# A change to a kernel

A Trainium2 kernel in raw Bass. Each change is traced through the code before it is run; then its result is given, and at the end why.

## The inputs

From the reference program:

~~~python
kernel_name = 'mk_gnn_resnorm_d2_gnn_r8_6b7390'
~~~

The reference program's inputs, by name, type and shape:

~~~text
x: float32 [1250, 512]
src: int32 [21250]
dst: int32 [21250]
edge_weight: float32 [21250]
node_vec1: float32 [1250, 1]
L0_gnn_f_w1: float32 [64, 16]
L0_gnn_f_b1: float32 [16]
L0_gnn_f_w2: float32 [16, 16]
L0_gnn_f_b2: float32 [16]
L0_gnn_s1_w: float32 [4, 16, 512]
L0_gnn_s1_b: float32 [4, 512]
L0_gnn_b1_w: float32 [4, 16, 512]
L0_gnn_b1_b: float32 [4, 512]
L0_gnn_wq: float32 [4, 512, 512]
L0_gnn_bq: float32 [4, 512]
L0_gnn_wk: float32 [4, 512, 512]
L0_gnn_bk: float32 [4, 512]
L0_gnn_wv: float32 [4, 512, 512]
L0_gnn_bv: float32 [4, 512]
L0_gnn_wo: float32 [4, 512, 512]
L0_gnn_bo: float32 [4, 512]
L0_gnn_s2_w: float32 [4, 16, 512]
L0_gnn_s2_b: float32 [4, 512]
L0_gnn_b2_w: float32 [4, 16, 512]
L0_gnn_b2_b: float32 [4, 512]
L0_gnn_m_w1: float32 [4, 512, 512]
L0_gnn_m_b1: float32 [4, 512]
L0_gnn_m_w2: float32 [4, 512, 512]
L0_gnn_m_b2: float32 [4, 512]
L1_gnn_weight: float32 [512, 512]
~~~

## The kernel

This version passes the check below. Parts that the changes do not touch are left out, as marked.

~~~python
# ... lines 1 to 4 stand in the diff
ALU = mybir.AluOpType
ACT = mybir.ActivationFunctionType
AX = mybir.AxisListType
F32 = mybir.dt.float32
F32R = mybir.dt.float32r
BF16 = mybir.dt.bfloat16
F16 = mybir.dt.float16
I32 = mybir.dt.int32
P = 128
N = 1250
NT = -(-N // P)
NP = NT * P
LAST = N - (NT - 1) * P
D = 512
KT = D // P
H = 4
DH = D // H
LAYERS = 4
# ... lines 23 to 25 left out
SCALE = float(DH) ** -0.5
ABSENT = -1e30
E = 21250
GK = 3
GE = GK * P
NG = -(-E // GE)
# ... lines 32 to 45 left out
AHEAD_PIECES = KT + 2
S1, S2, B1, B2, BV = range(5)
KINDS, CKINDS = 5, 4
BIAS_ROWS = 3 * LAYERS * KT
BIG = 3.0e38
# ... lines 51 to 69 stand in the diff
ACT_GROUPS = tuple(j for j in range(8) if j != DVE_GROUP)
TWO_PI = 6.283185307179586
TURN = (6.28125, 2029.0 / 2 ** 20, TWO_PI - 6.28125 - 2029.0 / 2 ** 20)
# ... lines 73 to 83 left out
LBUFS = 4
assert H * NT % LBUFS == 0
QKO = KT
MLP1 = QKO + 3 * H
MLP2 = MLP1 + KT
JOBS_AT = {1: ("v0",), 2: ("v1",), 3: ("v2",), 4: ("qk0",), 5: ("qk1",), 6: ("v3",), 7: ("v4",), 8: ("qk2", "v5"),
           9: ("qk3", "v6", "qk4", "v7")}
# ... lines 91 to 94 left out
PER = dict(
# ... lines 96 to 99 left out
    scores_ready=H * NT, masked=H * NT, exped=H * NT, recip_ready=H * NT,
# ... lines 101 to 105 left out
    piece_hi=4 * H + 2 * KT, piece_split=4 * H + 2 * KT, pads_zero=3,
    bias_cur=1,
)
def build(nc, T, out):
    ctx = ExitStack()
    with ctx:
        def sb(name, shape, dt, c=ctx):
            return c.enter_context(nc.sbuf_tensor(name, shape, dt))
        def sem(name):
            return ctx.enter_context(nc.semaphore(name))
        w_dram = nc.dram_tensor("w_table", [NT, P, N], F32).ap()
        l_dram = nc.dram_tensor("l_table", [NT, P, N], F32).ap()
# ... lines 118 to 122 left out
        bias_all = sb("bias_all", [P, 3, LAYERS, KT], F32)
# ... lines 124 to 142 left out
        with ExitStack() as prep:
            row_raw = sb("row_raw", [KINDS + CKINDS * C16, LAYERS * D], F32, prep)
            row_part = [sb("row_part0", [KINDS + CKINDS * C16, LAYERS * D], BF16, prep)]
# ... lines 146 to 150 left out
        with ExitStack() as prep:
# ... lines 152 to 155 left out
            hcond = sb("hcond", [C16, NP], F32, prep)
        x = sb("x", [P, NT, D], F32)
        with ExitStack() as fin:
# ... lines 159 to 165 stand in the diff
            mw_lo = [sb("mw1_lo", [P, KT, D], F32R, mlp)]
        with ExitStack() as fin:
            res = sb("res", [P, 2, D], F32, fin)
            lw_hi = sb("lw_hi", [P, KT, D], F32R, fin)
            lw_lo = sb("lw_lo", [P, KT, D], F32R, fin)
        q_hi = sb("q_hi", [P, NP], F32R)
        q_lo = sb("q_lo", [P, NP], F32R)
        k_hi = sb("k_hi", [P, NP], F32R)
        k_lo = sb("k_lo", [P, NP], F32R)
# ... lines 175 to 180 left out
        rest_of_counts = sb("rest_of_counts", [P, GAP], F32)
        yT = sb("yT", [P, NT, 2, KT, P], F32R)
        with ExitStack() as prep:
            rest_of_weights = sb("rest_of_weights", [P, V_HEAD], F32, prep)
            with ExitStack() as load:
                iota_i = sb("iota_i", [P, NP], I32, load)
# ... lines 187 to 190 left out
            with ExitStack() as full:
                oh_src = sb("oh_src", [P, P], BF16, full)
                oh_dst = sb("oh_dst", [P, 4, N], BF16, full)
            onehot = sb("onehot", [P, SBUFS, GK, NP], BF16, prep)
# ... lines 195 to 216 left out
        with ExitStack() as prep:
            row_part += [sb(f"row_part{i}", [KINDS + CKINDS * C16, LAYERS * D], BF16, prep) for i in (1, 2)]
            bias_rows = sb("bias_rows", [BIAS_ROWS, P], F32, prep)
# ... lines 220 to 226 left out
        with ExitStack() as prep:
# ... lines 228 to 230 left out
            iota_h = sb("iota_h", [P, NP], F16, prep)
            dist = sb("dist", [P, 2, NP], F16, prep)
# ... lines 233 to 235 left out
        prob = sb("prob", [P, 3, NP], F32)
        ps = ctx.enter_context(nc.psum_tensor("ps", [P, 8 * 512], F32))
        def bank(b, lo=0, hi=512):
            return ps[:, b * 512 + lo:b * 512 + hi]
        S = {name: sem(name) for name in PER}
        piece_in = [sem(f"piece_in{i}") for i in range(2)]
        first_in = [sem(f"first_in{i}") for i in range(AHEAD_PIECES)]
        stacks1_in, stacks2_in, bo_in, b2_in = sem("stacks1_in"), sem("stacks2_in"), sem("bo_in"), sem("b2_in")
        noise_in, f_in, bias_in, x_in, src_in, weight_in, dst_in = (
            sem(n) for n in ("noise_in", "f_in", "bias_in", "x_in", "src_in", "weight_in", "dst_in"))
        pre_set, rows_in, rchain, row_parts, stack_out, stack_set, ones_set = (
            sem(n) for n in ("pre_set", "rows_in", "rchain", "row_parts", "stack_out", "stack_set", "ones_set"))
        pchain, dchain, f_set, sin_ready, emb_ready, hraw, hsilu = (
            sem(n) for n in ("pchain", "dchain", "f_set", "sin_ready", "emb_ready", "hraw", "hsilu"))
        cond_raw, cond_hi, cond_parts, cond_turned, cstack_set, iota_set, iota_cast = (
            sem(n) for n in ("cond_raw", "cond_hi", "cond_parts", "cond_turned", "cstack_set", "iota_set", "iota_cast"))
        zero_source, zero_dma, zero_pool, zero_act = (sem(n) for n in ("zero_source", "zero_dma", "zero_pool", "zero_act"))
        src_cast, off_made, dst_cast, edges_turned, bias_turned, bias_copied, eplan = (
            sem(n) for n in ("src_cast", "off_made", "dst_cast", "edges_turned", "bias_turned", "bias_copied", "eplan"))
# ... lines 255 to 265 stand in the diff
        fvar, x0_bn = sem("fvar"), sem("x0_bn")
        pool_passed, dve_passed, act_passed = sem("pool_passed"), sem("dve_passed"), sem("act_passed")
        z_ready, z_hi_done, z_split, pad_zero = (sem(n) for n in ("z_ready", "z_hi_done", "z_split", "pad_zero"))
        wt_in = [sem(f"wt_in{i}") for i in range(3)]
        wt_turned, wt_hi_done, wt_split, agg_ready, agg_added, res_ready = (sem(n) for n in ("wt_turned", "wt_hi_done", "wt_split", "agg_ready", "agg_added", "res_ready"))
        stored = [sem(f"stored{i}") for i in range(2)]
# ... lines 272 to 278 left out
        def wo_bank(h, t):
            return {NT - 4: 2, NT - 3: 3, NT - 2: 4}.get(t, 7) if h == H - 1 else 7
# ... lines 281 to 286 left out
        NCHUNKS = ((0, 512), (512, HALF), (HALF, HALF + 512), (HALF + 512, NP))
# ... lines 288 to 294 left out
        def pieces(h, g, r):
            if h == H - 1 and g == GROUPS - 1:
                return {0: [MLP1], 1: [MLP1 + 1], 3: [MLP1 + 2]}.get(r, [])
            if r == 1 and g == 0:
                return []
            if r == 3 and g == 0:
                return [QKO + 3 * h + 2]
# ... lines 302 to 307 stand in the diff
            raw = piece[:, n % 2, :]
            if n < QKO:
                return raw, wv_hi[:, n, :], wv_lo[:, n, :]
            if n >= MLP1:
                which, t = divmod(n - MLP1, KT)
                return raw, mw_hi[which][:, t, :], mw_lo[which][:, t, :]
            what = (n - QKO) % 3
            if what == 2:
                return raw, wo_hi[:], wo_lo[:]
            return raw.rearrange("p (t n) -> p t n", t=KT), wqk_hi[:, what], wqk_lo[:, what]
# ... lines 318 to 323 left out
        def _(sp):
# ... lines 325 to 328 left out
                sp.dma_start(dst[FULL_G:NG, 0:TAIL_E], src[rows:E].rearrange("(o e) -> o e", o=1)).then_inc(loaded, 16)
            sp.dma_start(dst_i[FULL_G:NG, TAIL_E:GE],
                         T["dst"][E - (GE - TAIL_E):E].rearrange("(o e) -> o e", o=1)).then_inc(dst_in, 16)
# ... lines 332 to 344 stand in the diff
            for s in S.values():
# ... lines 346 to 351 stand in the diff
            for k, name in enumerate(("s1_w", "s2_w", "b1_w", "b2_w")):
                rows = slice(KINDS + k * C16, KINDS + (k + 1) * C16)
                sp.dma_start(row_raw[rows, :].rearrange("j (l d) -> j l d", l=LAYERS),
# ... lines 355 to 359 left out
            for i, (lo, hi) in enumerate(((0, HALF), (HALF, N))):
# ... lines 361 to 381 left out
            def load_b2(l):
                sp.wait_ge(S["bo_added"], START + l * PER["bo_added"] + NT)
                sp.dma_start(bo_rows[:], T["L0_gnn_m_b2"][bass.ds(l, 1), :].broadcast_to([P, D])).then_inc(b2_in, 16)
            def piece_rows(l, n):
                if QKO <= n < MLP1:
                    h, what = divmod(n - QKO, 3)
# ... lines 388 to 391 left out
                name, t = ("L0_gnn_wv", n) if n < QKO else (("L0_gnn_m_w1", n - MLP1) if n < MLP2 else ("L0_gnn_m_w2", n - MLP2))
                return T[name][bass.ds(l, 1), t * P:(t + 1) * P, :].rearrange("o p n -> p (o n)")
            def load_piece(l, n):
                sp.wait_ge(S["piece_split"], START + l * PER["piece_split"] + n - 1)
                dst = piece[:, n % 2, :]
                if QKO <= n < MLP1 and (n - QKO) % 3 < 2:
                    dst = dst.rearrange("p (t n) -> p t n", t=KT)
                sp.dma_start(dst, piece_rows(l, n)).then_inc(piece_in[n % 2], 16)
            sp.wait_ge(zero_dma, 16 * (len(ZERO_BY_DMA) + 2))
# ... lines 401 to 403 left out
            for n in range(AHEAD_PIECES):
                sp.dma_start(first_raw(n), piece_rows(0, n)).then_inc(first_in[n], 16)
# ... lines 406 to 408 left out
            sp.dma_start(x[0:LAST, NT - 1, :], T["x"][(NT - 1) * P:N, :]).then_inc(x_in, 16)
            def store_weights(i):
                lo, hi = W_PARTS[i]
                sp.dma_start(w_dram[lo:hi].rearrange("t p n -> p t n"), CW[:, 1, lo:hi, :]).then_inc(w_stored[i], 16)
            sp.wait_ge(tables_done, 1)
# ... lines 414 to 449 stand in the diff
                        load_piece(l + 1, n)
                    sp.wait_ge(S["b2_added"], START + l * PER["b2_added"] + NT)
                    load_bo(l + 1)
            for l in range(LAYERS):
                layer(l, l < LAYERS - 1)
            sp.wait_ge(S["masked"], START + LAYERS * PER["masked"])
            for i in range(LBUFS):
                sp.wait_ge(l_in[i], 16 * (LAYERS * H * NT // LBUFS + 1))
            sp.dma_start(x0[:, 0:NT - 1, :], T["x"][0:(NT - 1) * P, :].rearrange("(t p) d -> p t d", p=P)).then_inc(x0_in, 16)
            sp.dma_start(x0[0:LAST, NT - 1, :], T["x"][(NT - 1) * P:N, :]).then_inc(x0_in, 16)
            sp.wait_ge(S["o_ready"], START + LAYERS * PER["o_ready"])
            sp.dma_start(lw_raw[:], T["L1_gnn_weight"].rearrange("(t p) d -> p t d", p=P)).then_inc(lw_in, 16)
            sp.wait_ge(pad_zero, 1)
            for j in range(NT):
                if j >= 3:
                    sp.wait_ge(wt_turned, 3 * (j - 2))
                sp.dma_start(prob[:, j % 3, 0:N], w_dram[j]).then_inc(wt_in[j % 3], 16)
# ... lines 467 to 473 left out
        def _(pool):
# ... lines 475 to 477 left out
            pool.iota(iota_i[:], [[1, NP]], base=0, channel_multiplier=0).then_inc(iota_set, 1)
# ... lines 479 to 481 left out
            for half_, t in ZERO_BY_POOL:
                pool.memset(CW[:, half_, t, :], 0.0).then_inc(zero_pool, 1)
# ... lines 484 to 493 left out
            pool.memset(sin_a[:, N - HALF:HALF], 0.0).then_inc(f_set, 1)
# ... lines 495 to 497 left out
            def link(m):
                link_n[0] += 1
                m.then_inc(pchain, 1)
                pool.wait_ge(pchain, link_n[0])
# ... lines 502 to 507 stand in the diff
                link(pool.tensor_tensor(c32[:, 1], c32[:, 0], cparts[:, :, 0, :], ALU.subtract))
                pool.tensor_copy(cparts[:, :, 3, :], c32[:, 1]).then_inc(cond_parts, 1)
                link(pool.tensor_copy(cparts[:, :, 4, :], c32[:, 1]))
                pool.wait_ge(cond_parts, 1)
                link(pool.tensor_tensor(c32[:, 1], c32[:, 1], cparts[:, :, 3, :], ALU.subtract))
# ... lines 513 to 518 left out
            def weigh(c, lo, hi):
                for part in range(3):
# ... lines 521 to 523 left out
                    m = pool.tensor_tensor(o, oh, wp.unsqueeze(3).to_broadcast([P, hi - lo, GK, WIN]), ALU.mult)
# ... lines 525 to 529 left out
            for c in range(NCH):
# ... lines 531 to 535 left out
                for work in between.get(c, ()):
                    work()
            pool.wait_ge(bias_copied, 1)
            def layer(l, ahead):
                def wait(name, n):
                    pool.wait_ge(S[name], START + l * PER[name] + n)
                def settled():
                    pool.sem_inc(pool_passed, 1)
# ... lines 544 to 547 left out
                    pool.tensor_scalar(rs[:, i:i + 1], mv[:, i, 1:2], EPS, None, ALU.add).then_inc(S["var_eps"], 1)
                    wait("var_eps", n + 1)
                    pool.tensor_tensor(rs[:, i:i + 1], rs[:, i:i + 1], half[:], ALU.pow).then_inc(S["rstd_ready"], 1)
# ... lines 551 to 556 stand in the diff
                    pool.tensor_tensor(x[:, t, :], x[:, t, :], bo_rows[:], ALU.add).then_inc(S["bo_added"], 1)
                def add_b2(t):
                    wait("centered", NT + t + 1)
                    pool.tensor_tensor(x[:, t, :], x[:, t, :], bo_rows[:], ALU.add).then_inc(S["b2_added"], 1)
                def h_rest(c, half_):
                    wait("h_relu", 2 * c + half_ + 1)
                    pool.tensor_tensor(hT_lo[:, c % 2, 2 * half_:2 * half_ + 2, :], h32[:, half_],
                                       hT_hi[:, c % 2, 2 * half_:2 * half_ + 2, :].bitcast(F32), ALU.subtract)\
# ... lines 565 to 568 left out
                pool.tensor_copy(bias[:], bias_all[:, :, bass.ds(l, 1), :].rearrange("p k o t -> p k (o t)")).then_inc(S["bias_cur"], 1)
                for t in range(NT - 1 if l else 0, NT):
                    rsqrt(t)
                    if l == 0 and t == EARLY_STATS - 1:
                        pool.wait_ge(tables_done, 1)
# ... lines 574 to 581 stand in the diff
                pool.wait_ge(bo_in, l * 16 + 16)
                for t in range(NT):
                    add_bo(t)
# ... lines 585 to 614 left out
            for l in range(LAYERS):
                layer(l, l < LAYERS - 1)
            pool.wait_ge(S["m2_ready"], START + LAYERS * NT)
            pool.memset(prob[:, :, N:NP], 0.0).then_inc(pad_zero, 1)
# ... lines 619 to 625 left out
        def _(act):
            act.wait_ge(iota_set, 1)
            for t in ZERO_BY_ACT:
                act.activation(CW[:, 0, t, :], nil[:].to_broadcast([P, N]), ACT.Copy).then_inc(zero_act, 1)
                if t == 0:
                    act.wait_ge(iota_set, 3)
                    act.activation(iota_h[:], iota_i[:], ACT.Copy).then_inc(iota_cast, 1)
                    act.wait_ge(src_in, 32)
                    act.activation(ef[:, 0, :], src_i[:], ACT.Copy).then_inc(src_cast, 1)
                    act.wait_ge(dst_in, 48)
                    act.activation(ef[:, 2, :], dst_i[:], ACT.Copy).then_inc(dst_cast, 1)
            act.wait_ge(iota_cast, 1)
            def distance(group, q):
                act.activation(dist[:, q % 2, :], iota_h[:], ACT.Abs, bias=eT[:, 0, GK - 1, group:group + 1], scale=-1.0)\
# ... lines 640 to 647 stand in the diff
                else:
                    act.wait_ge(rchain, i)
                act.activation(row_part[i][:], row_raw[:], ACT.Copy).then_inc(row_parts, 1)
# ... lines 651 to 657 stand in the diff
            def silu(i):
                lo, hi = NCHUNKS[i]
                act.wait_ge(hraw, i + 1)
                act.activation(hcond[:, lo:hi], ps[0:C16, (6 + i % 2) * 512:(6 + i % 2) * 512 + hi - lo], ACT.Silu, bias=f_b1[:, 0:1])\
                   .then_inc(hsilu, 1)
            def cond_copy():
                act.wait_ge(cond_raw, 1)
                raw = bank(7, 0, NT * C16).rearrange("p (t c) -> p t c", c=C16)
                act.activation(c32[:, 0], raw, ACT.Copy).then_inc(cond_hi, 1)
                act.activation(cparts[:, :, 0:3, :], raw.unsqueeze(2).to_broadcast([P, NT, 3, C16]), ACT.Copy).then_inc(cond_hi, 1)
            def cond_stack():
                act.wait_ge(cond_turned, 1)
                for b, lo, hi in ((6, 0, 8 * P), (7, 8 * P, NP)):
                    act.activation(cstack[0:SLOTS * C16, lo:hi], bank(b).bitcast(BF16)[0:SLOTS * C16, 0:hi - lo], ACT.Copy)\
                       .then_inc(cstack_set, 1)
            between = {6: (biases,), 8: (lambda: row_hi(0),), 13: (sines,), 17: (lambda: silu(0), lambda: silu(1)), 21: (lambda: row_hi(1),),
                       23: (lambda: silu(2), lambda: silu(3)), 28: (cond_copy,), 31: (lambda: row_hi(2),), 39: (cond_stack,),
                       **{44 + 2 * n: (lambda n=n: first_hi(n),) for n in range(AHEAD_PIECES)}}
            act.wait_ge(eplan, 2)
            flag = act.value_load(grow_i[0:1, NG:NG + 1], min_val=0, max_val=1)
            for n in range(NG):
                for work in between.get(n, ()):
# ... lines 680 to 682 left out
                with act.If(flag < 1):
# ... lines 684 to 686 left out
                    act.wait_ge(a_onehot, START + q)
                    if n + 1 < NG:
                        distance(n + 1 if (n + 1) % UNROLL_G != DVE_GROUP else n + 2, q + 1)
                    act.wait_ge(a_dist, START + q + 1)
                    act.wait_ge(e_sum, START + n - AHEAD)
                    act.activation(onehot[:, n % SBUFS, GK - 1, :], dist[:, q % 2, :], ACT.Relu, bias=1.0, scale=-1.0)\
                       .then_inc(a_onehot, 1)
            act.wait_ge(tables_done, 1)
# ... lines 695 to 697 left out
            def log_counts(n):
                t = L_ORDER[n]
                act.activation(CW[:, 0, t, :], CW[:, 0, t, :], ACT.Ln, bias=tiny[:], scale=2.0).then_inc(log_made, 1)
            def layer(l, ahead):
                def wait(name, n):
                    act.wait_ge(S[name], START + l * PER[name] + n)
                def y_hi_(n, after=0):
                    t = n % NT
                    wait("y_turned", after * PER["y_turned"] + n + 1)
                    if l == 0 and n < NT and not after:
                        weights_stored(t)
                    act.activation(y_tile(t)[0], bank(5 + n % 2).rearrange("p (k c) -> p k c", k=KT),
                                   ACT.Copy).then_inc(S["y_hi"], 1)
                def qk_hi_(h, c):
                    wait("qk_ready", GROUPS * h + c + 1)
                    if l == 0 and h == 0:
                        for i in QK_STORES.get(c, ()):
                            act.wait_ge(l_stored[i], 16 * L_STORES[i])
# ... lines 716 to 720 left out
                def v_hi_(t):
# ... lines 722 to 724 left out
                    act.activation(v_hi[:, t, :], bank(job_bank(f"v{t}")), ACT.Copy).then_inc(S["v_hi"], 1)
                def exp(i):
                    wait("masked", i + 1)
# ... lines 728 to 737 stand in the diff
                    if h == H - 1 and g == GROUPS - 1:
                        if r < 2:
                            wait("o_part", r + 1)
# ... lines 741 to 745 left out
                    act.activation(o, i, ACT.Copy).then_inc(S["pt_hi"], 1)
                def o_hi_(h, g):
                    wait("o_ready", GROUPS * h + g + 1)
                    wait("wo_ready", NT * h + 2 * g)
                    act.activation(oT_hi[:], bank(7, 0, PAIR), ACT.Copy).then_inc(S["o_hi"], 1)
# ... lines 751 to 762 left out
                def piece_hi(n, after=0):
                    if n < QKO or n >= MLP2:
                        wait("o_ready", H * GROUPS)
                    elif n >= MLP1:
                        wait("masked", H * NT)
                    elif (n - QKO) % 3 < 2:
                        wait("qk_ready", GROUPS * ((n - QKO) // 3 + after * H))
                    else:
# ... lines 771 to 777 stand in the diff
                    else:
                        qk_hi_(0, int(name[2:]))
                wait("m2_ready", 0)
                wait("bias_cur", 1)
                for t in range(1, NT):
                    if t > 1:
                        y_hi_(t)
                    for name in JOBS_AT.get(t, ()):
                        job_hi(name)
                    if l == 0:
                        for n in ACT_L_AT.get(t, ()):
                            log_counts(n)
# ... lines 790 to 793 left out
                for h in range(H):
                    for g in range(GROUPS):
# ... lines 796 to 801 left out
                        for r in range(5):
# ... lines 803 to 809 left out
                            for n in pieces(h, g, r):
                                piece_hi(n)
# ... lines 812 to 817 left out
                piece_hi(MLP2 - 1)
                y_hi_(NT + 1)
                o_hi_(H - 1, GROUPS - 1)
                for n in range(2):
                    piece_hi(MLP2 + n)
                for c in range(GROUPS):
# ... lines 824 to 829 left out
                    if c == 0:
                        for n in range(2, KT):
                            piece_hi(MLP2 + n)
                    elif ahead and c < GROUPS - 1:
                        piece_hi(2 * c - 2, 1)
                        piece_hi(2 * c - 1, 1)
# ... lines 836 to 838 left out
            for n in range(2):
                for i in ((0, 1, 2), (3,))[n]:
                    log_counts(i)
# ... lines 842 to 847 stand in the diff
                act.wait_ge(lw_turned, t + 1)
                act.activation(lw_hi[:, t, :], bank(5 + t % 2), ACT.Copy).then_inc(lw_hi_done, 1)
            for t in range(NT):
                act.wait_ge(x1_turned, t + 1)
                act.activation(y_tile(t)[0], bank(5 + t % 2).rearrange("p (k c) -> p k c", k=KT), ACT.Copy)\
                   .then_inc(x1_hi, 1)
                if t:
                    act.wait_ge(z_ready, t)
                    act.activation(z_hi[:, t - 1, :], bank(3 + (t - 1) % 2), ACT.Copy).then_inc(z_hi_done, 1)
            act.wait_ge(z_ready, NT)
            act.activation(z_hi[:, NT - 1, :], bank(3 + (NT - 1) % 2), ACT.Copy).then_inc(z_hi_done, 1)
            for j in range(NT):
                for r, (lo, hi) in enumerate(WT_ROUNDS):
# ... lines 861 to 864 left out
                    act.activation(WT_hi[:, j % 2, lo:hi, :], bank(5 + n % 2, 0, (hi - lo) * P).rearrange("p (k c) -> p k c", c=P),
                                   ACT.Copy).then_inc(wt_hi_done, 1)
        @block.vector
        def _(dve):
            dve.memset(ef[:, 3, :], 0.0).then_inc(pre_set, 1)
            dve.memset(CW[:, 1, ZERO_SOURCE, :], 0.0).then_inc(zero_source, 1)
# ... lines 871 to 876 left out
            def link(m):
                link_n[0] += 1
                m.then_inc(dchain, 1)
                dve.wait_ge(dchain, link_n[0])
            dve.wait_ge(dst_cast, 1)
            link(dve.tensor_reduce(gcol[:, 0:1], ef[:, 2, :], AX.X, ALU.min))
            link(dve.tensor_scalar(gcol[:, 0:1], gcol[:, 0:1], float(N - WIN), None, ALU.min))
            dve.tensor_scalar(ef[:, 1, :], ef[:, 2, :], gcol[:, 0:1], None, ALU.subtract).then_inc(off_made, 1)
# ... lines 885 to 909 left out
            def window(c, first):
                off = eT[:, 1, :, first].rearrange("p b g -> p g b")
# ... lines 912 to 927 left out
            dve.wait_ge(zero_dma, 16 * (len(ZERO_BY_DMA) + 2))
            def first_stats(t):
                dve.bn_stats(bn[:, t % 2, :], x[:, t, :]).then_inc(S["bn_done"], 1)
                dve.wait_ge(S["bn_done"], START + t + 1)
                dve.bn_aggr(mv[:, t, :], bn[:, t % 2, :]).then_inc(S["stats_ready"], 1)
            def groups(i):
                for j in range(UNROLL_G):
                    dve.wait_ge(e_sum, START + i * UNROLL_G + j + 1)
# ... lines 936 to 944 left out
                    dve.wait_ge(e_count, START + i * UNROLL_G + j)
# ... lines 946 to 974 left out
            def row_rest(i):
                dve.wait_ge(row_parts, i + 1)
                dve.tensor_tensor(row_raw[:], row_raw[:], row_part[i][:], ALU.subtract).then_inc(rchain, 1)
# ... lines 978 to 982 left out
            for i in range(NG // UNROLL_G - 1):
                for work in between.get(i, ()):
# ... lines 985 to 989 left out
            with dve.If(flag < 1):
                groups(NG // UNROLL_G - 1)
                dve.wait_ge(e_chain, START + 3 * NG)
                dve.wait_ge(e_count, START + NG)
            with dve.Else():
                with dve.Fori(0, NT) as s:
                    with dve.Fori(0, NG) as g:
                        for b in range(GK):
                            step = s * NG * GK + g * GK + b
                            dve.wait_ge(g_chain, START + 3 * step)
                            dve.tensor_scalar(oh_src[:], iota_h[:, bass.ds(s * P, P)], eT[:, 0, b, bass.ds(g, 1)],
                                              None, ALU.is_equal)
                            dve.tensor_scalar(oh_dst[:, 0, :], iota_h[:, 0:N], eT[:, 2, b, bass.ds(g, 1)],
                                              None, ALU.is_equal).then_inc(g_chain, 1)
                            dve.wait_ge(g_chain, START + 3 * step + 1)
                            for part in range(3):
                                m = dve.tensor_tensor(oh_dst[:, 1 + part, :], oh_dst[:, 0, :],
                                                      wpart[:, part, bass.ds(g, 1), b].to_broadcast([P, N]), ALU.mult)
                            m.then_inc(g_onehot, 1)
                            dve.wait_ge(g_sum, step + 1)
                            for k in range(2):
                                dst = CW[:, k, bass.ds(s, 1), :].rearrange("p o n -> p (o n)")
# ... lines 1012 to 1023 stand in the diff
                def rows_of(n):
                    if n < NT:
                        return y1[:, n % 3, :], 2 * (n % 2)
                    return y2[:, n % 2, :], 0
                def center(n):
# ... lines 1029 to 1036 left out
                    dve.scalar_tensor_tensor(out=y, in0=x[:, n % NT, :], scalar=mv[:, n, 0:1], in1=bank(b),
                                             op0=ALU.subtract, op1=ALU.mult).then_inc(S["centered"], 1)
                def norm(n):
# ... lines 1040 to 1042 left out
                    dve.scalar_tensor_tensor(out=y, in0=y, scalar=rs[:, n:n + 1], in1=bank(b + 1),
                                             op0=ALU.mult, op1=ALU.add).then_inc(S["y_ready"], 1)
                def y_lo_(n):
                    wait("y_hi", n + 1)
                    dve.tensor_tensor(y_tile(n % NT)[1], bank(5 + n % 2).rearrange("p (k c) -> p k c", k=KT),
                                      y_tile(n % NT)[0].bitcast(F32), ALU.subtract).then_inc(S["y_split"], 1)
                return wait, center, norm, y_lo_
            def layer(l, ahead):
                wait, center, norm, y_lo_ = normed(l)
                def settled():
                    dve.sem_inc(dve_passed, 1)
# ... lines 1054 to 1065 left out
                def qk_lo_(h, c):
                    wait("qk_hi", GROUPS * h + c + 1)
                    b, at = qk_bank(h, c), 0
                    for i, first_col, end in QK_PARTS[c]:
                        cols = slice(first_col, end)
                        m = dve.scalar_tensor_tensor(out=(q_lo, k_lo)[i][:, cols], in0=bank(b, at, at + end - first_col),
                                                     scalar=bias[:, i, h:h + 1], in1=(q_hi, k_hi)[i][:, cols].bitcast(F32),
                                                     op0=ALU.add, op1=ALU.subtract)
                        at += end - first_col
                    m.then_inc(S["qk_split"], 1)
                def v_lo_(t):
                    wait("v_hi", t + 1)
                    dve.tensor_tensor(v_lo[:, t, :], bank(job_bank(f"v{t}")), v_hi[:, t, :].bitcast(F32),
                                      ALU.subtract).then_inc(S["v_split"], 1)
                def mask(i):
                    wait("scores_ready", i + 1)
# ... lines 1082 to 1093 stand in the diff
                    wait("exped", i + 1)
                    dve.reciprocal(rinv[:, r], rsum[:, r]).then_inc(S["inverted"], 1)
                    wait("inverted", i + 1)
                    dve.scalar_tensor_tensor(out=rnorm[:, i % 8:i % 8 + 1], in0=nmax[:, r], scalar=-ABSENT * SCALE * 0.1, in1=rinv[:, r],
                                             op0=ALU.is_lt, op1=ALU.mult).then_inc(S["recip_ready"], 1)
                def pt_lo_(h, g, r):
# ... lines 1100 to 1103 left out
                    dve.tensor_tensor(lo, i, hi.bitcast(F32), ALU.subtract).then_inc(S["pt_split"], 1)
                def o_lo_(h, g):
                    wait("o_hi", GROUPS * h + g + 1)
                    dve.tensor_tensor(oT_lo[:], bank(7, 0, PAIR), oT_hi[:].bitcast(F32), ALU.subtract).then_inc(S["o_split"], 1)
                def add_wo(h, t):
# ... lines 1109 to 1115 left out
                    dve.scalar_tensor_tensor(out=x[:, t, :], in0=bank(wo_bank(h, t)), scalar=rnorm[:, i % 8:i % 8 + 1], in1=x[:, t, :],
                                             op0=ALU.mult, op1=ALU.add).then_inc(S["x_added"], 1)
                def add_mlp(t):
                    wait("m2_ready", t + 1)
# ... lines 1120 to 1125 stand in the diff
                        qk_lo_(0, int(name[2:]))
                wait("bias_cur", 1)
                for t in range(2, NT):
                    for name in JOBS_AT.get(t - 1, ()):
# ... lines 1130 to 1134 left out
                        norm(t + 2)
                    if l == 0:
                        if EARLY_STATS <= t + 3 < NT:
# ... lines 1138 to 1157 stand in the diff
                        i = NT * h + 2 * g + 2
                        if g:
                            recip(i - 2)
# ... lines 1161 to 1165 left out
                        for r in range(5):
# ... lines 1167 to 1178 left out
                            if r in (0, 2) and not (last and not more):
                                if g:
                                    add_wo(h, 2 * g - 2 + r // 2)
                                elif h:
# ... lines 1183 to 1190 stand in the diff
                            stats(NT + 2 * g - 2)
                            stats(NT + 2 * g - 1)
                    if h < H - 1:
# ... lines 1194 to 1233 left out
            def first(l, step):
                wait, center, norm, y_lo_ = normed(l)
                if step < 2:
                    center(step)
# ... lines 1238 to 1243 stand in the diff
                first(0, step)
            for l in range(LAYERS):
                layer(l, l < LAYERS - 1)
# ... lines 1247 to 1258 left out
            def norm_x1(t):
                dve.wait_ge(frstd, t + 1)
                dve.tensor_scalar(x[:, t, :], x[:, t, :], mv[:, t % 4, 0:1], rs[:, t % 4:t % 4 + 1], ALU.subtract, ALU.mult)\
                   .then_inc(x1_ready, 1)
            def z_lo_(t):
                dve.wait_ge(z_hi_done, t + 1)
                dve.tensor_tensor(z_lo[:, t, :], bank(3 + t % 2), z_hi[:, t, :].bitcast(F32), ALU.subtract).then_inc(z_split, 1)
            dve.wait_ge(S["x_mlp"], START + LAYERS * NT)
            dve.wait_ge(x0_in, 32)
            residual(0)
            for t in range(KT):
                dve.wait_ge(lw_hi_done, t + 1)
                dve.tensor_tensor(lw_lo[:, t, :], bank(5 + t % 2), lw_hi[:, t, :].bitcast(F32), ALU.subtract).then_inc(lw_split, 1)
# ... lines 1272 to 1276 left out
            for t in range(NT):
# ... lines 1278 to 1280 left out
                dve.tensor_tensor(y_tile(t)[1], bank(5 + t % 2).rearrange("p (k c) -> p k c", k=KT),
                                  y_tile(t)[0].bitcast(F32), ALU.subtract).then_inc(x1_split, 1)
# ... lines 1283 to 1289 left out
            def result(j):
# ... lines 1291 to 1294 left out
                dve.tensor_scalar(res[:, j % 2, :], x[:, j, :], mv[:, n % 4, 0:1], rs[:, n % 4:n % 4 + 1],
                                  ALU.subtract, ALU.mult).then_inc(res_ready, 1)
# ... lines 1297 to 1302 left out
            for j in range(NT):
                for r, (lo, hi) in enumerate(WT_ROUNDS):
                    n = 3 * j + r
                    dve.wait_ge(wt_hi_done, n + 1)
                    dve.tensor_tensor(WT_lo[:, j % 2, lo:hi, :], bank(5 + n % 2, 0, (hi - lo) * P).rearrange("p (k c) -> p k c", c=P),
                                      WT_hi[:, j % 2, lo:hi, :].bitcast(F32), ALU.subtract).then_inc(wt_split, 1)
# ... lines 1309 to 1314 left out
        def _(pe):
# ... lines 1316 to 1341 left out
            def turn_biases():
                pe.wait_ge(bias_in, 48)
                pe.transpose(bank(7, 0, BIAS_ROWS), bias_rows[:], ident[0:BIAS_ROWS, 0:BIAS_ROWS]).then_inc(bias_turned, 1)
            def hidden_cond(i):
                lo, hi = NCHUNKS[i]
                if i == 0:
                    pe.wait_ge(f_in, 16 * 5)
                    pe.wait_ge(emb_ready, 1)
                    pe.wait_ge(bias_copied, 1)
# ... lines 1351 to 1354 left out
                mm(ps[0:C16, (6 + i % 2) * 512:(6 + i % 2) * 512 + hi - lo], f_w1[rows, :], sin_a[rows, cols], True, True).then_inc(hraw, 1)
# ... lines 1356 to 1372 left out
            for n in range(NG):
                for work in between.get(n, ()):
                    work()
                with pe.If(flag < 1):
# ... lines 1377 to 1382 left out
                    if n % UNROLL_G != DVE_GROUP:
                        pe.wait_ge(a_onehot, START + n - n // UNROLL_G)
                    pe.wait_ge(e_chain, START + 3 * (n - 1))
                    pe.wait_ge(e_count, START + n - 1)
# ... lines 1387 to 1392 left out
            with pe.If(flag < 1):
                pe.wait_ge(e_chain, START + 3 * (NG - 1))
                pe.wait_ge(e_count, START + NG - 1)
            with pe.Else():
                with pe.Fori(0, NT) as s:
                    with pe.Fori(0, NG) as g:
                        for b in range(GK):
                            step = s * NG * GK + g * GK + b
                            pe.wait_ge(g_onehot, step + 1)
                            pe.wait_ge(g_chain, START + 3 * step)
# ... lines 1403 to 1408 left out
                pe.wait_ge(g_chain, START + 3 * NT * ET)
            pe.wait_ge(cstack_set, 2)
            def normed(l):
                def wait(name, n):
                    pe.wait_ge(S[name], START + l * PER[name] + n)
                def cond(n):
# ... lines 1415 to 1421 left out
                    elif n == NT:
                        wait("masked", H * NT)
# ... lines 1424 to 1428 left out
                def turn_y(n):
# ... lines 1430 to 1434 left out
                    if n in (NT, NT + 1):
                        wait("pt_split", PER["pt_split"] - 1 + n - NT)
# ... lines 1437 to 1443 left out
            def layer(l, ahead):
# ... lines 1445 to 1458 left out
                def qk(h, c):
# ... lines 1460 to 1462 left out
                    elif c < 3:
                        wait("masked", NT * h)
                    else:
                        wait("qk_split", GROUPS * h + c - 2)
                    if c == 0:
                        wait("piece_split", QKO + 3 * h + 2)
# ... lines 1469 to 1476 left out
                def values(t):
                    wait("y_split", t + 1)
                    job_bank_free(f"v{t}")
                    if t == 0:
                        wait("piece_split", QKO)
# ... lines 1482 to 1486 left out
                def scores(i, chunks):
                    for b in chunks:
                        if b in (0, 2, 3):
                            wait("masked", i if b == 2 else max(i - 1, 0))
                        lo, hi = max(b * 512, (i % 2) * N), min((b + 1) * 512, (i % 2 + 1) * N)
                        off = (i % 2) * N
# ... lines 1493 to 1527 left out
                def project(h, g, j):
# ... lines 1529 to 1534 left out
                    if g == 0 and j == 0:
                        wait("piece_split", QKO + 3 * h + 3)
                    cols = slice(j * P, (j + 1) * P)
                    mm3(bank(b), oT_hi[:, cols], oT_lo[:, cols], wo_hi[:], wo_lo[:], True, True).then_inc(S["wo_ready"], 1)
                def hidden(c, half_):
# ... lines 1540 to 1546 left out
                    if n == 0:
                        wait("piece_split", MLP2)
# ... lines 1549 to 1554 left out
                def mlp_out(t):
# ... lines 1556 to 1564 left out
                    if t == 0:
                        wait("piece_split", MLP2 + KT)
# ... lines 1567 to 1668 left out
            pe.wait_ge(tables_done, 1)
# ... lines 1670 to 1674 left out
            pe.wait_ge(S["y_split"], START + LAYERS * PER["y_split"])
# ... lines 1676 to 1744 left out
~~~

## The check

Each version is built for the chip and then run in the instruction-level simulator with its race detector on. The run must end, and the outputs must be finite and agree with the reference within bounds. A version can fail by a data race, a semaphore race, a deadlock, NaN or inf, wrong values, a read of memory that it has not written, or a refusal by the build. The simulator fills memory that was never written with NaN and refuses most reads of bytes that still belong to an earlier tile.

## Change 1, to the kernel above

~~~diff
--- before.py
+++ after.py
@@ -1,4 +1,3 @@
-import math
 from contextlib import ExitStack
 import concourse.bass as bass
 from concourse import mybir
@@ -51,19 +50,19 @@
 COND_PART = (0, 0, 0, 1, 1, 2)
 WEIGHT_PART = (0, 1, 2, 0, 1, 0)
 START = NT
-GAP = NT * N - 8 * NP
+GAP = NT * N - 4 * N - 4 * NP
 V_HEAD = NT * N - NT * 2 * D
 ZERO_BY_DMA, ZERO_SOURCE = range(7), NT - 1
 ZERO_BY_POOL = ((1, 7), (1, 8), (0, 9))
 ZERO_BY_ACT = range(9)
 W_PARTS = ((0, 2), (8, 10), (2, 4), (4, 6), (6, 8))
-L_ORDER = (4, 5, 6, 7, 8, 0, 1, 2, 3, 9)
-L_STORE = (0, 0, 1, 1, 2, 3, 3, 3, 3, 3)
-L_STORES = (2, 2, 1, 5)
+L_ORDER = (4, 5, 6, 7, 8, 9, 0, 1, 2, 3)
+L_STORE = (0, 0, 1, 1, 2, 2, 3, 4, 5, 6)
+L_STORES = (2, 2, 2, 1, 1, 1, 1)
 QK_STORES = {0: (0,), 1: (1,), 4: (2,)}
-ACT_L_AT = {1: (4,), 2: (5,), 3: (6,), 4: (7, 8), 5: (9,)}
+ACT_L_AT = {1: (6,), 2: (7,), 3: (8,), 4: (9,)}
+FALLS_AT = {"v0": (1, 2, 3), "qk2": (4,), "v5": (5,), "qk3": (6,), "qk4": (7, 8), "v7": (9,)}
 FALL = 2.0e27
-LN2 = math.log(2.0)
 EARLY_STATS = 5
 HALF = NP // 2
 DVE_GROUP = 0
@@ -159,7 +158,7 @@
             x0 = sb("x0", [P, NT, D], F32, fin)
         with ExitStack() as tables:
             CW = sb("CW", [P, 2, NT, N], F32, tables)
-        Lr = sb("Lr", [P, LBUFS, NP], F32)
+        Lr = sb("Lr", [P, LBUFS, N], F32)
         with ExitStack() as mlp:
             y2 = sb("y2", [P, 2, D], F32, mlp)
             mw_hi = [sb("mw1_hi", [P, KT, D], F32R, mlp)]
@@ -255,11 +254,10 @@
         a_dist, a_onehot = sem("a_dist"), sem("a_onehot")
         e_win, e_parts, e_onehot, e_sum, e_count, e_chain = (sem(n) for n in ("e_win", "e_parts", "e_onehot", "e_sum", "e_count", "e_chain"))
         g_chain, g_onehot, g_sum = (sem(n) for n in ("g_chain", "g_onehot", "g_sum"))
-        tables_done, log_made, log_fell, l_made = (sem(n) for n in ("tables_done", "log_made", "log_fell", "l_made"))
+        tables_done, log_made, log_fell = (sem(n) for n in ("tables_done", "log_made", "log_fell"))
         w_stored = [sem(f"w_stored{i}") for i in range(len(W_PARTS))]
         x0_in = sem("x0_in")
         l_stored = [sem(f"l_stored{i}") for i in range(len(L_STORES))]
-        l_out = [sem(f"l_out{i}") for i in range(LBUFS)]
         l_in = [sem(f"l_in{i}") for i in range(LBUFS)]
         lw_in, lw_turned, lw_hi_done, lw_split = (sem(n) for n in ("lw_in", "lw_turned", "lw_hi_done", "lw_split"))
         fchain, fstats, frstd, x1_ready, x1_turned, x1_hi, x1_split = (sem(n) for n in ("fchain", "fstats", "frstd", "x1_ready", "x1_turned", "x1_hi", "x1_split"))
@@ -302,6 +300,8 @@
             if r == 1 and 0 < g < 3 and h < H - 1:
                 return [QKO + 3 * (h + 1) + g - 1]
             return []
+        def is_query(n):
+            return QKO <= n < MLP1 and (n - QKO) % 3 == 0
         def first_raw(n):
             return wv_raw[:, n, :] if n < QKO else wqk_raw[:, n - QKO]
         def piece_parts(n):
@@ -332,13 +332,13 @@
             for s in counted_groups:
                 sp.sem_inc(s, START)
             sp.wait_ge(zero_source, 1)
-            for t in ZERO_BY_DMA:
-                sp.dma_start(CW[:, 1, t, :], CW[:, 1, ZERO_SOURCE, :]).then_inc(zero_dma, 16)
             zeros = CW[:, 1, ZERO_SOURCE, :].bitcast(BF16)
             sp.dma_start(stacks[0:SLOTS * C16, CKINDS:KINDS, :],
                          zeros[0:SLOTS * C16, 0:(KINDS - CKINDS) * D].rearrange("p (k d) -> p k d", d=D)).then_inc(zero_dma, 16)
             sp.dma_start(stacks[SLOTS * C16:STACK, S2 + 1:KINDS, :],
                          zeros[SLOTS * C16:STACK, 0:(KINDS - 1 - S2) * D].rearrange("p (k d) -> p k d", d=D)).then_inc(zero_dma, 16)
+            for t in ZERO_BY_DMA:
+                sp.dma_start(CW[:, 1, t, :], CW[:, 1, ZERO_SOURCE, :]).then_inc(zero_dma, 16)
             sp.wait_ge(ones_set, 1)
             sp.dma_start(stacks[SLOTS * C16:STACK, S1:S2 + 1, :],
                          cstack[SLOTS * C16:STACK, 0:2 * D].rearrange("p (k d) -> p k d", d=D)).then_inc(stack_set, 16)
@@ -346,6 +346,8 @@
                 sp.sem_inc(s, START)
             for s in piece_in:
                 sp.sem_inc(s, 16 * AHEAD_PIECES // 2)
+            for s in l_in:
+                sp.sem_inc(s, 16)
             for i, name in enumerate(("L0_gnn_bq", "L0_gnn_bk", "L0_gnn_m_b1")):
                 rows = slice(i * LAYERS * KT, (i + 1) * LAYERS * KT)
                 sp.dma_start(bias_rows[rows, :], T[name].rearrange("l (t p) -> (l t) p", p=P)).then_inc(bias_in, 16)
@@ -414,36 +416,23 @@
             for i in range(3):
                 store_weights(i)
             for n, t in enumerate(L_ORDER):
-                sp.wait_ge(log_made, n + 1)
+                sp.wait_ge(log_fell, n + 1)
                 sp.dma_start(l_dram[t], CW[:, 0, t, :]).then_inc(l_stored[L_STORE[n]], 16)
                 if n in (1, 2):
                     store_weights(n + 2)
             for i, count in enumerate(L_STORES):
                 sp.wait_ge(l_stored[i], 16 * count)
-            for i in range(LBUFS):
-                sp.dma_start(Lr[:, i, 0:N], l_dram[i]).then_inc(l_in[i], 16)
             load_bo(0)
             def layer(l, ahead):
                 sp.wait_ge(S["m2_ready"], START + l * NT)
                 load_stacks(l, slice(S2, CKINDS, 2), slice(S2, CKINDS, 2), stacks2_in)
                 for n in range(AHEAD_PIECES, AHEAD_PIECES + 2):
                     load_piece(l, n)
-                if l == 0:
-                    for i in range(NT + 1):
-                        if i < NT:
-                            sp.wait_ge(l_made, i + 1)
-                            sp.dma_start(l_dram[i], Lr[:, i % LBUFS, 0:N]).then_inc(l_out[i % LBUFS], 16)
-                        if i:
-                            sp.wait_ge(l_out[(i - 1) % LBUFS], 16 * ((i - 1) // LBUFS + 1))
-                            sp.wait_ge(S["masked"], START + i)
-                            sp.dma_start(Lr[:, (i - 1) % LBUFS, 0:N], l_dram[(i + 3) % NT]).then_inc(l_in[(i - 1) % LBUFS], 16)
-                        if i == 4:
-                            load_piece(l, AHEAD_PIECES + 2)
                 if ahead:
                     sp.wait_ge(S["v_ready"], START + l * PER["v_ready"] + NT)
                     start_rows(l + 1)
                 load_b2(l)
-                for n in range(AHEAD_PIECES + 2 + (l == 0), PER["piece_split"]):
+                for n in range(AHEAD_PIECES + 2, PER["piece_split"]):
                     load_piece(l, n)
                 if ahead:
                     for n in range(AHEAD_PIECES):
@@ -502,6 +491,8 @@
             def first_rest(n):
                 pool.wait_ge(S["piece_hi"], START + n + 1)
                 _, hi, lo = piece_parts(n)
+                if is_query(n):
+                    link(pool.tensor_scalar(first_raw(n), first_raw(n), SCALE, None, ALU.mult))
                 pool.tensor_tensor(lo, first_raw(n), hi.bitcast(F32), ALU.subtract).then_inc(S["piece_split"], 1)
             def cond_rest():
                 pool.wait_ge(cond_hi, 2)
@@ -551,6 +542,8 @@
                 def rest(n, after=0):
                     wait("piece_hi", after * PER["piece_hi"] + n + 1)
                     raw, hi, lo = piece_parts(n)
+                    if is_query(n):
+                        link(pool.tensor_scalar(raw, raw, SCALE, None, ALU.mult))
                     pool.tensor_tensor(lo, raw, hi.bitcast(F32), ALU.subtract).then_inc(S["piece_split"], 1)
                 def add_bo(t):
                     wait("centered", t + 1)
@@ -574,8 +567,6 @@
                         for n in range(AHEAD_PIECES):
                             first_rest(n)
                 wait("y_turned", NT)
-                if l == 0:
-                    pool.wait_ge(log_made, NT)
                 settled()
                 for b in range(3):
                     pool.memset(prob[:, b, N:NP], 0.0).then_inc(S["pads_zero"], 1)
@@ -640,8 +631,9 @@
                    .then_inc(a_dist, 1)
             def biases():
                 act.wait_ge(bias_turned, 1)
-                act.activation(bias_all[:].rearrange("p k l t -> p (k l t)"), bank(7, 0, BIAS_ROWS), ACT.Copy)\
-                   .then_inc(bias_copied, 1)
+                of_all = bias_all[:].rearrange("p k l t -> p (k l t)")
+                act.activation(of_all[:, 0:LAYERS * KT], bank(7, 0, LAYERS * KT), ACT.Copy, scale=SCALE)
+                act.activation(of_all[:, LAYERS * KT:BIAS_ROWS], bank(7, LAYERS * KT, BIAS_ROWS), ACT.Copy).then_inc(bias_copied, 1)
             def row_hi(i):
                 if i == 0:
                     act.wait_ge(rows_in, 16 * (KINDS + CKINDS))
@@ -651,7 +643,7 @@
             def first_hi(n):
                 act.wait_ge(first_in[n], 16)
                 _, hi, _ = piece_parts(n)
-                act.activation(hi, first_raw(n), ACT.Copy).then_inc(S["piece_hi"], 1)
+                act.activation(hi, first_raw(n), ACT.Copy, scale=SCALE if is_query(n) else 1.0).then_inc(S["piece_hi"], 1)
             def sines():
                 act.wait_ge(sin_ready, 1)
                 act.activation(sin_a[:], sin_a[:], ACT.Sin).then_inc(emb_ready, 1)
@@ -728,10 +720,10 @@
                     buf = prob[:, i % 3, 0:N]
                     act.activation(buf, buf, ACT.Exp, bias=nmax[:, i % 4:i % 4 + 1], scale=-1.0,
                                    accum_out=rsum[:, i % 4:i % 4 + 1]).then_inc(S["exped"], 1)
-                    if l == 0 and i < NT:
-                        return
                     wait("masked", i + 1)
-                    act.dma_start(Lr[:, i % LBUFS, 0:N], l_dram[(i + LBUFS) % NT]).then_inc(l_in[i % LBUFS], 16)
+                    if l == 0 and i < LBUFS:
+                        act.wait_ge(l_stored[3 + i], 16)
+                    act.dma_start(Lr[:, i % LBUFS, :], l_dram[(i + LBUFS) % NT]).then_inc(l_in[i % LBUFS], 16)
                 def pt_hi_(h, g, r):
                     n = (GROUPS * h + g) * 5 + r
                     wait("turned", n + 1)
@@ -771,7 +763,7 @@
                         wait("wo_ready", NT * ((n - QKO) // 3))
                     act.wait_ge(piece_in[n % 2], (l + after) * 8 * PER["piece_split"] + 16 * (n // 2 + 1))
                     raw, hi, _ = piece_parts(n)
-                    act.activation(hi, raw, ACT.Copy).then_inc(S["piece_hi"], 1)
+                    act.activation(hi, raw, ACT.Copy, scale=SCALE if is_query(n) else 1.0).then_inc(S["piece_hi"], 1)
                 def job_hi(name):
                     if name[0] == "v":
                         v_hi_(int(name[1:]))
@@ -842,6 +834,8 @@
                 act.wait_ge(S["y_turned"], START + n + 1)
                 weights_stored(n)
                 act.activation(y_tile(n)[0], bank(5 + n % 2).rearrange("p (k c) -> p k c", k=KT), ACT.Copy).then_inc(S["y_hi"], 1)
+            for i in (4, 5):
+                log_counts(i)
             for l in range(LAYERS):
                 layer(l, l < LAYERS - 1)
             for t in range(KT):
@@ -1012,12 +1006,10 @@
                                 dve.tensor_tensor(dst, dst, ps[:, k * 1536:k * 1536 + N], ALU.add).then_inc(g_chain, 1)
                 dve.wait_ge(g_chain, START + 3 * NT * ET)
             dve.memset(viol[:], 0.0).then_inc(tables_done, 1)
-            def count_table(i):
-                buf = Lr[:, i % LBUFS, 0:N]
-                dve.wait_ge(l_in[i % LBUFS], 16 * (i // LBUFS + 1))
+            def fall(n):
+                buf = CW[:, 0, L_ORDER[n], :]
+                dve.wait_ge(log_made, n + 1)
                 dve.scalar_tensor_tensor(out=buf, in0=buf, scalar=FALL, in1=buf, op0=ALU.mult, op1=ALU.min).then_inc(log_fell, 1)
-                dve.wait_ge(log_fell, i + 1)
-                dve.tensor_scalar(buf, buf, LN2, 1.0 / SCALE, ALU.subtract, ALU.mult).then_inc(l_made, 1)
             def normed(l):
                 def wait(name, n):
                     dve.wait_ge(S[name], START + l * PER[name] + n)
@@ -1082,12 +1074,12 @@
                     if i >= 3:
                         g, j = divmod(i - 3, 2)
                         wait("turned", 5 * g + (5 if j else 3))
-                    if l == 0 and i < NT:
-                        dve.wait_ge(l_made, i + 1)
+                    if l == 0 and i < LBUFS:
+                        dve.wait_ge(log_fell, NT - LBUFS + i + 1)
                     dve.wait_ge(l_in[i % LBUFS], l * (16 * H * NT // LBUFS) + 16 * (i // LBUFS + 1))
                     settled()
                     off = (i % 2) * N
-                    dve.tensor_tensor_reduce(prob[:, i % 3, 0:N], ps[:, off:off + N], Lr[:, i % LBUFS, 0:N], -SCALE, BIG,
+                    dve.tensor_tensor_reduce(prob[:, i % 3, 0:N], ps[:, off:off + N], Lr[:, i % LBUFS, :], -1.0, BIG,
                                              ALU.add, ALU.min, nmax[:, i % 4:i % 4 + 1]).then_inc(S["masked"], 1)
                 def recip(i):
                     r = slice(i % 4, i % 4 + 1)
@@ -1120,6 +1112,9 @@
                     wait("b2_added", t + 1)
                     dve.tensor_tensor(x[:, t, :], bank(4 + 3 * (t % 2)), x[:, t, :], ALU.add).then_inc(S["x_mlp"], 1)
                 def job_lo(name):
+                    if l == 0:
+                        for n in FALLS_AT.get(name, ()):
+                            fall(n)
                     if name[0] == "v":
                         v_lo_(int(name[1:]))
                     else:
@@ -1138,20 +1133,13 @@
                             stats(t + 3)
                     elif t == 3:
                         stats(NT - 1)
-                if l == 0:
-                    for i in range(2):
-                        count_table(i)
                 for name in JOBS_AT[NT - 1]:
                     job_lo(name)
                 mask(0)
-                if l == 0:
-                    count_table(2)
                 recip(0)
                 v_lo_(8)
                 mask(1)
                 v_lo_(9)
-                if l == 0:
-                    count_table(3)
                 for h in range(H):
                     for g in range(GROUPS):
                         last, more = g == GROUPS - 1, h < H - 1
@@ -1183,8 +1171,6 @@
                                     add_wo(h - 1, NT - 2 + r // 2)
                             if r == 1 and not last:
                                 mask(i)
-                            if l == 0 and h == 0 and r in (2, 4) and 4 <= i + 1 + r // 4 < NT:
-                                count_table(i + 1 + r // 4)
                         if not last:
                             mask(i + 1)
                         if g and not last and not more:
@@ -1238,6 +1224,8 @@
                     norm(step)
                 else:
                     center(step)
+                    if l == 0 and step == 2:
+                        fall(0)
                     y_lo_(step - 2)
                     norm(step)
             for step in range(4):
~~~

### Trace

1. The diff, in order.
 - `import math` and `LN2` go.
 - `GAP`, `L_ORDER`, `L_STORE`, `L_STORES`, `ACT_L_AT` change, and `FALLS_AT` is new.
 - `Lr` shrinks from `[P, LBUFS, NP]` to `[P, LBUFS, N]`, so every tensor allocated after it moves.
 - Semaphores `l_made` and four `l_out` go; `l_stored` grows from 4 to 7.
 - `is_query` is new.
 - The order of the zeroing DMAs changes.
 - `l_in` is raised by 16 beforehand.
 - SP stores tables on `log_fell`; the four first loads of `Lr` and the layer-0 table loop go.
 - Pool scales raw query pieces and drops a `log_made` wait.
 - ACT scales the query bias and query hi parts; `exp` waits `l_stored[3 + i]`.
 - ACT takes logs 4 and 5 before the layers.
 - DVE `fall` replaces `count_table`; `mask` waits `log_fell` and uses scale -1.0.

2. Table order. ACT issues `log_counts` 0,1,2,3, then 4,5, then 6..9 at t = 1..4. DVE issues `fall(0)` at step 2, then 1,2,3 (v0), 4 (qk2), 5 (v5), 6 (qk3), 7,8 (qk4), 9 (v7). Both run 0 to 9, so `log_made, n + 1` and `log_fell, n + 1` name the right table. `L_STORE` counts are 2,2,2,1,1,1,1 and match `L_STORES`. This closes.

3. Can SP, ACT and DVE wait on each other? qk0 waits `l_stored[0]` = 32, tables 4 and 5, falls 0 and 1. qk1 needs falls 2 and 3, issued with v0. qk4 needs falls 4 and 5, issued by DVE with qk2 and v5, whose hi parts ACT made at t = 8, one trip earlier. `store_weights(3)` and `(4)` follow `log_fell` 2 and 3, which v0's falls give without waiting on a later y tile. No cycle shows in the printed lines.

4. `l_in` counts. The start value is 16. `mask(0)` asks 16; `mask(4)` asks 32, given by the load of `exp(0)`. Forty loads per layer over four buffers give 10 each; the end wait is 16 * (160 // 4 + 1) = 656 = 16 + 640. `exp(i)` loads table (i + 4) % 10: i = 0 takes 4, i = 6 takes 0, i = 39 takes 3 for the next layer. `l_stored[3 + i]` holds the reload off until the store has read those bytes. Counts agree.

5. Values. The q weights and q bias (rows 0..15 of 48) take SCALE, k does not, so scores carry SCALE once and -1.0 is right. Dropping LN2 shifts every present edge alike, which softmax cancels. Absent edges keep the large negative product that the old code also formed after scaling. For the query lo part Pool scales raw under `link`, which waits on `pchain` before the subtract, after `piece_hi` showed that ACT had read raw. The operands are fp32 in SBUF and legal for Pool.

6. Placement of `Lr`. The sum `GAP` = 12500 - 5000 - 5120 = 2380 makes 4N + 4NP + GAP = NT * N, so `Lr` starts where `CW` started, and q_hi, q_lo, k_hi, k_lo follow it. `Lr[:, i, :]` is then exactly `CW[:, 0, i, :]`, 5000 bytes each. In layer 0 the first four masks read the falls' results through the name `Lr`, with the bytes written as `CW`. Their order is closed by `dve.wait_ge(log_fell, NT - LBUFS + i + 1)`: 7 for i = 0, which is `fall(6)`, table 0. Whether the simulator objects to the change of name cannot be settled by these lines.

7. Does q/k still land on stored tables? Counting bytes from `CW`'s start: q_hi 20000..25120 (tables 4, 5), q_lo 25120..30240 (5, 6), k_hi 30240..35360 (6, 7), k_lo 35360..40480 (7, 8). If chunks are 512 columns in sequence, chunk 0 touches tables 4 and 5, and chunk 4 touches 6, 7, 8; the waits at c = 0, 1, 4 cover these. `QK_PARTS` is left out.

8. What else started at that address? Just before `tables` stands `x0 = sb("x0", [P, NT, D], F32, fin)`, whose own stack closes before `CW` is taken. So `x0` also starts at byte 0 of this region, by the same stack rule that `GAP` relies on. Its size is 10 * 512 * 4 = 20480 bytes. The old `Lr` was 4 * 1280 * 4 = 20480 bytes: an exact cover. The new `Lr` is 4 * 1250 * 4 = 20000 bytes. The last 480 bytes of `x0`, columns 392..511 of tile 9, now lie over whatever follows `Lr`.

9. Who uses bytes 20000..20480? `y2` `[P, 2, D]` starts at 20000, so `y2[:, 0, 0:120]`; also `q_hi[:, 0:120]`, and `res[:, 0, 0:120]` in the tail. SP loads x0 after `sp.wait_ge(S["masked"], START + LAYERS * PER["masked"])` and the `l_in` totals. Those waits protect `Lr`, and for `q_hi` the last scores are done once masked. They say nothing of `y2`.

10. When is `y2` used in the last layer? `rows_of(n)` gives `y2[:, n % 2, :]` for n >= NT, so n = 10, 12, ..., 18 write and read `y2[:, 0, :]` in `center` and `norm`, and PE then turns those rows. The norm for n >= NT needs x after head 3's output projection, thus after the last masks. The x0 DMA is issued after the last masks too. Is there an order between them? DVE waits `x0_in, 32` only after `S["x_mlp"]` has reached its last count, before `residual(0)`, long after these norms. SP's next printed wait, on `o_ready`, comes after both x0 starts. No line makes the DMA wait for `y2` to be finished, or `y2` wait for the DMA.

11. Effect. The second x0 DMA writes `x0[0:LAST, 9, :]`, 98 partitions, including bytes 20000..20480, while DVE writes and reads `y2[:, 0, 0:120]` on those partitions. Either order corrupts something: y2's norm rows, or the residual's copy of x in tile 9. The Trainium skill states that engines are unsynchronized and that DMA ordering comes from the completion semaphore, so nothing implicit orders the pair.

12. Remaining places. The reordered zeroing DMAs keep the total of 9 * 16. The dropped Pool wait on `log_made` sits behind `y_turned, NT`; the bank-reuse waits that would carry it are partly left out. Piece 8 of layer 0 now follows `load_b2`, as in the other layers.

13. Weighing: counts, scaling and stores hold together. The name change in step 6 is an uncertain risk. The overlap of `x0` with `y2` is present on every schedule, because no wait joins the two, so an unordered access in the last layer is the forecast, with wrong values behind it.

Verdict before the run: it fails with a data race (chance of passing: 6 in 100).

### Result

The version read memory that it had not written, or went out of bounds.

~~~text
RuntimeError: Attempt to read data for sbuf tensor Lr (id: 43) accessed memory that's potentially conflicting with
  - CW (line 112, 
~~~

## Trying a fix

Step 6 names this fault: `mask` reads as `Lr` (id 43) bytes last written as `CW`; the message is cut after line 112. Layer 0's first four masks must read `CW[:, 0, i, :]`. Steps 8 to 11 name a second: the last `x0` load must wait until `y2` is finished, which `pad_zero` shows.

~~~diff
--- before.py
+++ after.py
@@ -446,8 +446,8 @@
                 sp.wait_ge(l_in[i], 16 * (LAYERS * H * NT // LBUFS + 1))
             sp.dma_start(x0[:, 0:NT - 1, :], T["x"][0:(NT - 1) * P, :].rearrange("(t p) d -> p t d", p=P)).then_inc(x0_in, 16)
-            sp.dma_start(x0[0:LAST, NT - 1, :], T["x"][(NT - 1) * P:N, :]).then_inc(x0_in, 16)
             sp.wait_ge(S["o_ready"], START + LAYERS * PER["o_ready"])
             sp.dma_start(lw_raw[:], T["L1_gnn_weight"].rearrange("(t p) d -> p t d", p=P)).then_inc(lw_in, 16)
             sp.wait_ge(pad_zero, 1)
+            sp.dma_start(x0[0:LAST, NT - 1, :], T["x"][(NT - 1) * P:N, :]).then_inc(x0_in, 16)
             for j in range(NT):
                 if j >= 3:
@@ -1080,5 +1080,6 @@
                     settled()
                     off = (i % 2) * N
-                    dve.tensor_tensor_reduce(prob[:, i % 3, 0:N], ps[:, off:off + N], Lr[:, i % LBUFS, :], -1.0, BIG,
+                    table = CW[:, 0, i, :] if l == 0 and i < LBUFS else Lr[:, i % LBUFS, :]
+                    dve.tensor_tensor_reduce(prob[:, i % 3, 0:N], ps[:, off:off + N], table, -1.0, BIG,
                                              ALU.add, ALU.min, nmax[:, i % 4:i % 4 + 1]).then_inc(S["masked"], 1)
                 def recip(i):
~~~

Buffers 0 to 3 hold tables 0 to 3 until `exp(i)` reloads them after `masked`, so reading through `CW` gives the same values under the owning name. `pad_zero` follows the last `m2_ready`, hence every turn of `y2`, and needs nothing from the residual, so no cycle arises; `x0_in` still totals 32. Left-out lines, above all Pool's dropped `log_made` wait and the residual's order before `res`, may hide another fault. Chance of passing: 77 in 100.

The patched version passed the check.

The run confirms that reading tables 0 to 3 as `CW` satisfies the check; the patched version was not run on a chip. "must read `CW[:, 0, i, :]`" is too strong: writing them as `Lr` would do too. That edit only quiets the check. The moved `x0` load, tested by no run alone, orders a separate overlap; waiting for `pad_zero` is later than the last read of `y2`.

## Why change 1 failed

The rule is the check's own: most reads of bytes that still belong to an earlier tile are refused. Before the change, the loads `sp.dma_start(Lr[:, i, 0:N], l_dram[i])` wrote those bytes as `Lr` before any mask read them. The wait on `log_fell` that came in their place gives order, not the name.

Address, values and order are unchanged by the new operand of `mask`. This read would therefore give a chip the right data, and only the checker objects.

The `x0` load falls under another rule: a DMA into bytes that another tensor still uses must be ordered after that tensor's last use, here by a wait that covers it.

The trace in hindsight. Step 6 reached the place and left it open: "Whether the simulator objects to the change of name cannot be settled by these lines." The check's statement makes the objection likely, since the simulator "refuses most reads of bytes that still belong to an earlier tile". No printed line writes tables 0 to 3 as `Lr` before `mask(0)`, so the refusal comes in layer 0.

Step 13 then called this "an uncertain risk" and ranked a last-layer overlap above it, although the run stops long before that layer.

That second fault, steps 8 to 11, stands on the printed code, but no run reported it: the patched version already holds the last `x0` load back behind `pad_zero`. Only step 11's "Either order corrupts something" goes too far: an x0 DMA that landed after the last use of `y2[:, 0, :]` would harm nothing. Step 10's "thus after the last masks" does not follow from the projection: in head 3 `add_wo(h, 2 * g - 2 + r // 2)` already finishes tile 0 in group 1, before later masks. The order it claims rests on `wait("masked", H * NT)` under `elif n == NT:` in PE's `cond`. The counts in steps 2, 4, 6 and 7 hold on recount. Step 1 is wrong that every tensor allocated after `Lr` moves: by the sum in step 6, `yT` and the tensors behind `rest_of_counts` keep their place.

To carry over. When a change replaces a load into a buffer by data already lying at the same bytes under an earlier tensor's name, check that every read uses the name under which those bytes were last written; an ordering wait does not satisfy this simulator.
